# A change to a kernel

A Trainium2 kernel in raw Bass. Each change is traced through the code before it is run; then its result is given, and at the end why.

## The inputs

From the reference program:

~~~python
kernel_name = 'mk_adaln_ffn_d2_seqx_r4_cb9d26'
~~~

The reference program's inputs, by name, type and shape:

~~~text
x: float32 [4, 512, 256]
cond_8: float32 [4, 8]
L0_cond_weight: float32 [8, 256, 256]
L0_cond_mask: float32 [256, 256]
L0_cond_bias: float32 [256]
L0_ffn_router_w: float32 [8, 256]
L0_ffn_expert_weights: float32 [8, 256, 256]
L1_cond_W_base: float32 [256, 256]
L1_cond_b_base: float32 [256]
L1_cond_As: float32 [8, 16, 256]
L1_cond_Bs: float32 [8, 256, 16]
L1_ffn_gate_w: float32 [256, 8]
L1_ffn_exp_gate: float32 [8, 256, 352]
L1_ffn_exp_up: float32 [8, 256, 352]
L1_ffn_exp_down: float32 [8, 352, 256]
L1_ffn_sh_gate: float32 [2, 256, 352]
L1_ffn_sh_up: float32 [2, 256, 352]
L1_ffn_sh_down: float32 [2, 352, 256]
~~~

## The kernel

This version passes the check below. Parts that the changes do not touch are left out, as marked.

~~~python
from contextlib import ExitStack
import concourse.bass as bass
from concourse import mybir
ALU = mybir.AluOpType
ACT = mybir.ActivationFunctionType
AX = mybir.AxisListType
F32 = mybir.dt.float32
F16 = mybir.dt.float16
I32 = mybir.dt.int32
P = 128
HI, LO = 0, 1
PASSES = ((HI, HI), (LO, HI), (HI, LO))
SWB = 64.0
SH0 = SWB
SX = 8.0
SW = 64.0
SWC = 32.0
SH1 = SX * SWC
SA = 512.0
LORA_SCALE = 2.0
EPS_TOPK = 1e-6
FAR = 1e30
def build_program(nc, cond_row, cond_er, xT, x, wc, mask, bias0, router, w0, wbase, bias1, lora_a, lora_b,
                  gate, w1, out):
    _, KT, N = xT.shape
    D = KT * P
    B = cond_er.shape[1]
    G = wc.shape[1]
    E = gate.shape[2]
    S = N // B
    NT = N // P
    TPB = S // P
    PAIRS = E // 2
    PW = 2 * D
    NEXP, WE = w1.shape[1:]
    FT = 3
    F = (WE - FT * D) // (2 * KT)
    FS = [min(P, F - P * f) for f in range(FT)]
    SHARED = NEXP - E
    FLAT = NEXP * WE
    NP = NT
    PIECE = FLAT // NP
    K_TOP = 2
    TILES = (N * K_TOP + E * (P - 1)) // P
    PAD = E // 2
    LOOPS = (TILES - 5) // 2
    TWO = NT // 2
    UN = SHARED * B
    EARLY = B + 1
    YR = 8
    w1_flat = w1.rearrange("p e w -> p (e w)")
    slot_rows = nc.dram_tensor("slot_rows", (TILES * P, 2 * D), F16).ap()
    slot_out = nc.dram_tensor("slot_out", (TILES * P, D), F32).ap()
    with ExitStack() as ctx:
        def sb(name, shape, dt, where=ctx):
            return where.enter_context(nc.sbuf_tensor(name, shape, dt))
        def sem(name):
            return ctx.enter_context(nc.semaphore(name))
        def flat(ap):
            return ap.rearrange("p a b -> p (a b)")
        xs = sb("xs", [P, NT, 2, KT, P], F16)
        hs = sb("hs", [P, 2, KT, N], F16)
        x1 = sb("x1", [P, NT, D], F32)
        w1s = sb("w1s", [P, 2, FLAT], F16)
# ... lines 65 to 67 left out
        ycol = sb("ycol", [P, B * G], F32)
# ... lines 69 to 72 left out
        ident16 = sb("ident16", [P, P], F16)
        before = sb("before", [P, P], F16)
        ones16 = sb("ones16", [P, P], F16)
        zrow = sb("zrow", [P, 2 * D], F16)
        rank_e = sb("rank_e", [P, E], F32)
        tile_no = sb("tile_no", [1, TILES, E], F32)
        t1 = sb("t1", [P, NT, E], F32)
# ... lines 80 to 90 left out
        base = sb("base", [P, E], F32)
        idx = sb("idx", [P, 2, NT], I32)
        tef = sb("tef", [1, TILES], F32)
        te = sb("te", [1, TILES], I32)
        te4 = sb("te4", [1, LOOPS, 4], I32)
        exp_warm = sb("exp_warm", [1, 1], F32)
        l0 = ExitStack()
        w0s = sb("w0s", [P, 2, KT, E * D], F16, l0)
        first = ExitStack()
        wbs = sb("wbs", [P, B, 2, KT, D], F16, first)
        mask_in = sb("mask_in", [P, KT * D], F32, first)
        wacc = sb("wacc", [P, B, KT * D], F32, first)
        first.close()
        second = ExitStack()
# ... lines 105 to 112 left out
        sil = sb("sil", [P, 2, S], F32)
        prod = sb("prod", [P, 2, S], F32)
        acts = sb("acts", [P, 2, FT, 2, S], F16)
        rows = sb("rows", [P, 2, 2 * D], F16)
        rT = sb("rT", [P, 2, 2, KT, P], F16)
        ract = sb("ract", [P, 2, 2, F], F16)
        aT = sb("aT", [P, 2, FT, 2, P], F16)
        yb = sb("yb", [P, 2, D], F32)
        yg = sb("yg", [P, YR, K_TOP, D], F32)
        wc_in = x1[:].rearrange("p a b -> p (a b)").rearrange("p (g w) -> p g w", g=G)
        w0_in = [w1s[:, hl, FLAT - (n + 1) * 2 * KT * PW:FLAT - n * 2 * KT * PW].bitcast(F32)
                 .rearrange("p (k w) -> p k w", k=KT) for hl in range(2) for n in range(2)]
# ... lines 125 to 127 left out
        diag = w1s[:, HI, diag_at:diag_at + 2 * 2 * G * P].bitcast(F32).rearrange("p (b g m) -> p b g m", b=2, g=G)
        bank = [ctx.enter_context(nc.psum_tensor(f"bank{i}", [P, 512], F32)) for i in range(8)]
        bank16 = [b[:].bitcast(F16) for b in bank]
# ... lines 131 to 135 left out
        sm = {n: sem(n) for n in names}
        s_wc = [sem(f"s_wc{c}") for c in range(4)]
        s_xin = [sem(f"s_xin{c}") for c in range(B)]
        s_w0in = [sem(f"s_w0in{c}") for c in range(PAIRS)]
        s_piece = [sem(f"s_piece{c}") for c in range(NP)]
        s_row = [sem(f"s_row{c}") for c in range(2)]
        s_yst = [sem(f"s_yst{c}") for c in range(2)]
        s_yg = [sem(f"s_yg{c}") for c in range(YR)]
        SMALL = 16 * 5
        block = ctx.enter_context(nc.Block())
        def w_gu(hl, e, k, g, f):
            o = e * WE + k * 2 * F + g * F + f * P
            return w1s[:, hl, o:o + FS[f]]
# ... lines 149 to 155 left out
        def turned():
            return bank[6][:, 0:2 * D].rearrange("p (t k n) -> p t k n", t=2, k=KT)
        def known(i):
            return not isinstance(i, int) or 0 <= i < TILES
        def again(i):
            return not isinstance(i, int) or i >= 2
        def landed(i, par):
            return i * 8 + (16 - 8 * par)
        def run_tiles(eng, step, ahead):
            for s in range(-2, 3):
                step(s, s % 2)
            pairs = (TILES - 3 - ahead) // 2
            with eng.Fori(0, pairs) as j:
                step(j * 2 + 3, 1)
                step(j * 2 + 4, 0)
            for s in range(3 + 2 * pairs, TILES + 1):
                step(s, s % 2)
        @block.sync
        def _(sp):
# ... lines 175 to 183 left out
            for c in range(B):
                sp.dma_start(x_in[c], xT[:, :, c * S:(c + 1) * S]).then_inc(s_xin[c], 16)
                sp.dma_start(w0_in[c], w0[:, :, c * PW:(c + 1) * PW]).then_inc(s_w0in[c], 16)
            sp.wait_ge(sm["s_wacc"], 2)
            sp.wait_ge(sm["s_wbp"], 1)
            sp.dma_start(x1[:], x).then_inc(sm["s_xm"], 16)
            sp.wait_ge(sm["s_hlo"], B * KT)
            sp.wait_ge(sm["s_xlo"], B)
            sp.dma_start(la[:], lora_a).then_inc(sm["s_lw"], 16)
            sp.dma_start(lb[:], lora_b).then_inc(sm["s_lw"], 16)
            sp.dma_start(wb_in[:], wbase).then_inc(sm["s_lw"], 16)
            for i in range(NP):
# ... lines 196 to 198 left out
                if i == 3:
                    sp.wait_ge(sm["s_const"], 1)
                    sp.dma_start(slot_rows.rearrange("(i p) w -> p i w", p=P),
                                 zrow[:].unsqueeze(1).to_broadcast([P, TILES, 2 * D])).then_inc(sm["s_zero"], 16)
            def load(i, par):
                sp.dma_start(rows[:, par], slot_rows[bass.ds(i * P, P), :]).then_inc(s_row[par], 16)
            def step(s, par):
                if known(s + 4):
                    sp.wait_ge(sm["s_ra"], s + 3)
                    load(s + 4, par)
                if known(s - 1):
                    sp.wait_ge(sm["s_ry"], s)
                    sp.dma_start(slot_out[bass.ds((s - 1) * P, P), :], yb[:, 1 - par]).then_inc(s_yst[1 - par], 16)
            sp.wait_ge(sm["s_scat"], 16 * K_TOP * NT)
            load(0, 0)
            load(1, 1)
            run_tiles(sp, step, 4)
            for t in range(0, NT, 2):
                sp.wait_ge(sm["s_acc"], (UN - B) * TPB + t + 2)
                sp.wait_ge(sm["s_cmb"], (t + 2) * K_TOP)
                sp.dma_start(out[:, t:t + 2], x1[:, t:t + 2]).then_inc(sm["s_out"], 16)
            sp.wait_ge(sm["s_out"], 16 * TWO)
        @block.gpsimd
        def _(pool):
            done = [0]
            def link(ins):
                done[0] += 1
                ins.then_inc(sm["s_pool"], 1)
                pool.wait_ge(sm["s_pool"], done[0])
            link(nc.gpsimd.memset(ident[:], 0.0))
            link(nc.gpsimd.affine_select(out=ident[:], in_=ident[:], compare_op=ALU.not_equal, fill=1.0, base=0,
                                         pattern=[[-1, P]], channel_multiplier=1))
            nc.gpsimd.memset(zrow[:], 0.0)
            nc.gpsimd.iota(rank_e[:], [[-1, E]], base=E, channel_multiplier=0, allow_small_or_imprecise_dtypes=True)
            nc.gpsimd.iota(tile_no[:], [[1, TILES], [0, E]], base=0, channel_multiplier=0,
                           allow_small_or_imprecise_dtypes=True)
# ... lines 235 to 251 left out
            for i in range(NP):
                pool.wait_ge(sm["s_pcsc"], i + 1)
                nc.gpsimd.tensor_tensor(w1s[:, LO, i * PIECE:(i + 1) * PIECE], piece[:, i % 2],
                                        w1s[:, HI, i * PIECE:(i + 1) * PIECE], ALU.subtract).then_inc(sm["s_pclo"], 1)
            pool.wait_ge(sm["s_zero"], 16)
            pool.wait_ge(sm["s_idx"], 1)
            pool.wait_ge(sm["s_rows"], NT)
            for t in range(NT):
                for k in range(K_TOP):
                    pool.indirect_dma_start(slot_rows, bass.IndirectOffsetOnAxis(idx[:, k, t:t + 1], 0),
                                            xs[:, t].rearrange("p a k n -> p (a k n)"), None).then_inc(sm["s_scat"], 16)
            pool.wait_ge(s_yst[0], 16 * ((TILES + 1) // 2))
            pool.wait_ge(s_yst[1], 16 * (TILES // 2))
            for t in range(NT):
                if t >= YR:
                    pool.wait_ge(sm["s_cmb"], (t - YR + 1) * K_TOP)
                for k in range(K_TOP):
                    pool.indirect_dma_start(yg[:, t % YR, k], None, slot_out,
                                            bass.IndirectOffsetOnAxis(idx[:, k, t:t + 1], 0)).then_inc(s_yg[t % YR], 16)
        @block.scalar
        def _(act):
            def h_hi(layer, c):
                for o in range(KT):
                    i = layer * B * KT + c * KT + o
                    act.wait_ge(sm["s_h"], i + 1)
                    nc.scalar.activation(hs[:, HI, o, c * S:(c + 1) * S], bank[4 + i % 2][:], ACT.Identity,
                                         bias=b_sc[:, layer, o:o + 1]).then_inc(sm["s_hhi"], 1)
            def x_hi(c):
                act.wait_ge(s_xin[c], 16)
                nc.scalar.activation(chunk(c, HI), x_in[c].rearrange("p k (t n) -> p k t n", n=P),
                                     ACT.Copy).then_inc(sm["s_xhi"], 1)
            def wb_hi(b):
                act.wait_ge(sm["s_wacc"], b + 1)
                nc.scalar.activation(flat(wbs[:, b, HI]), wacc[:, b], ACT.Copy).then_inc(sm["s_wbhi"], 1)
            def w0_hi(j):
                act.wait_ge(s_w0in[j], 16)
                nc.scalar.activation(w0s[:, HI, :, j * PW:(j + 1) * PW], w0_in[j], ACT.Copy,
                                     scale=SW).then_inc(sm["s_w0hi"], 1)
                act.wait_ge(sm["s_w0hi"], j + 1)
                nc.scalar.activation(w0_in[j], w0_in[j], ACT.Copy, scale=SW).then_inc(sm["s_w0sc"], 1)
# ... lines 292 to 297 left out
            act.wait_ge(sm["s_small"], SMALL)
            nc.scalar.activation(rs[:, :, HI], rin[:], ACT.Copy, scale=SW).then_inc(sm["s_rsp"], 1)
            x_hi(0)
            x_hi(1)
            wb_hi(0)
            wb_hi(1)
            x_hi(2)
            wb_hi(2)
            h_hi(0, 0)
            wb_hi(3)
            x_hi(3)
            h_hi(0, 1)
            w0_hi(0)
            h_hi(0, 2)
            w0_hi(1)
            h_hi(0, 3)
            nc.scalar.activation(exp_warm[:], ident[0:1, 0:1], ACT.Exp)
            def exps(n, tiles, scale):
                act.wait_ge(sm["s_exq"], n + 1)
                nc.scalar.activation(ex[:, tiles], ex[:, tiles], ACT.Exp, scale=scale).then_inc(sm["s_exp"], 1)
            exps(0, slice(0, NT // 2), 1.0 / (SH0 * SW))
            w0_hi(2)
            w0_hi(3)
            act.wait_ge(sm["s_xm"], 16)
            act.wait_ge(sm["s_r0"], 1)
            def add_bias(t):
                nc.scalar.activation(x1[:, t], x1[:, t], ACT.Identity, bias=BIAS[:, t:t + 1]).then_inc(sm["s_bias"], 1)
            def tr_hi(m):
                act.wait_ge(sm["s_tr"], m + 1)
                nc.scalar.activation(xs[:, 2 * m:2 * m + 2, HI], turned(), ACT.Copy, scale=SX).then_inc(sm["s_trhi"], 1)
            def copy_rows(c, tiles=(0, TPB - 1)):
                for t in range(c * TPB + tiles[0], c * TPB + tiles[1] + 1):
                    act.wait_ge(sm["s_rt"], t + 1)
                    nc.scalar.activation(xs[:, t].rearrange("p a k n -> p (a k n)"), bank16[4 + t % 2][:, 0:2 * D],
                                         ACT.Copy).then_inc(sm["s_rows"], 1)
            def split_piece(i):
                act.wait_ge(s_piece[i], 16)
# ... lines 335 to 361 left out
            def shared_act(i):
                u, f = i // FT, i % FT
                M = FS[f]
# ... lines 365 to 387 left out
            def step(s, par):
                i, q = s + 1, 1 - par
                if known(i):
                    act.wait_ge(sm["s_rg"], i + 1)
                    if again(i):
                        act.wait_ge(sm["s_rprod"], i - 1)
                    nc.scalar.activation(sil[:, q, 0:F], bank[2 * q][:, 0:F], ACT.Silu,
                                         scale=1.0 / (SH1 * SW)).then_inc(sm["s_rsil"], 1)
                    act.wait_ge(sm["s_rprod"], i + 1)
                    if again(i):
                        act.wait_ge(sm["s_rc"], i - 1)
                    nc.scalar.activation(ract[:, q, HI], prod[:, q, 0:F], ACT.Copy).then_inc(sm["s_rhi"], 1)
                i = s - 1
                if known(i):
                    act.wait_ge(sm["s_rd"], i + 1)
                    if again(i):
                        act.wait_ge(s_yst[q], landed(i - 2, q))
                    nc.scalar.activation(yb[:, q], bank[6 + q][:, 0:D], ACT.Copy).then_inc(sm["s_ry"], 1)
            act.wait_ge(sm["s_prod"], EARLY * FT)
            run_tiles(act, step, 1)
            act.wait_ge(sm["s_rprod"], TILES)
            for i in range(EARLY * FT, UN * FT):
                shared_act(i)
        @block.vector
        def _(dve):
            done = [0]
            def link(ins):
                done[0] += 1
                ins.then_inc(sm["s_dve"], 1)
                dve.wait_ge(sm["s_dve"], done[0])
            def h_lo(layer, c):
                for o in range(KT):
                    i = layer * B * KT + c * KT + o
                    dve.wait_ge(sm["s_hhi"], i + 1)
                    nc.vector.scalar_tensor_tensor(hs[:, LO, o, c * S:(c + 1) * S], bank[4 + i % 2][:],
                                                   b_sc[:, layer, o:o + 1], hs[:, HI, o, c * S:(c + 1) * S],
                                                   ALU.add, ALU.subtract).then_inc(sm["s_hlo"], 1)
            def masked(b):
                src = wacc[:, b] if b < 2 else bank[4 + b][:]
                if b == 2:
                    dve.wait_ge(sm["s_wbp"], 1)
                nc.vector.scalar_tensor_tensor(wacc[:, b], src, SWB, mask_in[:], ALU.mult,
                                               ALU.mult).then_inc(sm["s_wacc"], 1)
            def wb_lo(b):
                dve.wait_ge(sm["s_wbhi"], b + 1)
                nc.vector.tensor_tensor(flat(wbs[:, b, LO]), wacc[:, b], flat(wbs[:, b, HI]),
                                        ALU.subtract).then_inc(sm["s_wblo"], 1)
# ... lines 435 to 454 left out
            wb_lo(0)
            dve.wait_ge(sm["s_rsp"], 1)
            nc.vector.scalar_tensor_tensor(rs[:, :, LO].rearrange("p a k e -> p a (k e)"),
                                           rin[:].rearrange("p a k e -> p a (k e)"), SW,
                                           rs[:, :, HI].rearrange("p a k e -> p a (k e)"),
                                           ALU.mult, ALU.subtract).then_inc(sm["s_rsp"], 1)
            masked(2)
            wb_lo(1)
            masked(3)
            wb_lo(2)
            h_lo(0, 0)
# ... lines 466 to 479 left out
            def largest(tiles):
                top(lg[:, tiles], M1, oh1, tiles)
                nc.vector.tensor_tensor(ex[:, tiles], lg[:, tiles], each(M1, tiles), ALU.subtract).then_inc(sm["s_exq"], 1)
            def second(tiles):
                link(nc.vector.scalar_tensor_tensor(t2[:, tiles], oh1[:, tiles], -FAR, lg[:, tiles], ALU.mult, ALU.add))
                top(t2[:, tiles], M2, oh2, tiles)
                link(nc.vector.tensor_tensor(t1[:, tiles], oh1[:, tiles], oh2[:, tiles], ALU.add))
            def shares0(half, tiles):
                dve.wait_ge(sm["s_exp"], half + 1)
                link(nc.vector.tensor_tensor(t1[:, tiles], ex[:, tiles], t1[:, tiles], ALU.mult))
                link(nc.vector.tensor_reduce(S2[:, tiles], t1[:, tiles], AX.X, ALU.add))
                link(nc.vector.tensor_reduce(SUM[:, tiles], ex[:, tiles], AX.X, ALU.add))
                link(nc.vector.scalar_tensor_tensor(S2[:, tiles], SUM[:, tiles], EPS_TOPK, S2[:, tiles], ALU.mult, ALU.add))
                link(nc.vector.reciprocal(REC[:, tiles], S2[:, tiles]))
                link(nc.vector.tensor_scalar(REC[:, tiles], REC[:, tiles], 1.0 / (SH0 * SW), None, ALU.mult))
                link(nc.vector.tensor_tensor(coef[:, tiles], t1[:, tiles], each(REC, tiles), ALU.mult))
                link(nc.vector.tensor_tensor(t1[:, tiles], t1[:, tiles], coef[:, tiles], ALU.mult))
                link(nc.vector.tensor_reduce(S2[:, tiles], t1[:, tiles], AX.X, ALU.add))
                link(nc.vector.reciprocal(SUM[:, tiles], SUM[:, tiles]))
                nc.vector.scalar_tensor_tensor(BIAS[:, tiles], S2[:, tiles], SH0 * SW, SUM[:, tiles], ALU.mult,
                                               ALU.mult).then_inc(sm["s_r0"], 1)
            def take_logits(layer, half, tiles):
                dve.wait_ge(sm["s_log"], 4 if layer else half + 1)
                at = bank[6 + layer][:, tiles.start * E:tiles.stop * E].rearrange("p (t e) -> p t e", e=E)
                ins = nc.vector.tensor_copy(lg[:, tiles], at)
                ins.then_inc(sm["s_lg"], 1)
                dve.wait_ge(sm["s_lg"], 2 * layer + half + 1)
            HALVES = [slice(0, NT // 2), slice(NT // 2, NT)]
            ALL = slice(0, NT)
            dve.wait_ge(sm["s_const"], 1)
            take_logits(0, 0, HALVES[0])
            h_lo(0, 2)
            largest(HALVES[0])
            h_lo(0, 3)
            second(HALVES[0])
            take_logits(0, 1, HALVES[1])
            shares0(0, HALVES[0])
            def tr_lo(m):
                dve.wait_ge(sm["s_trhi"], m + 1)
                nc.vector.scalar_tensor_tensor(xs[:, 2 * m:2 * m + 2, LO], turned(), SX, xs[:, 2 * m:2 * m + 2, HI],
                                               ALU.mult, ALU.subtract).then_inc(sm["s_trlo"], 1)
# ... lines 521 to 577 left out
            def slots():
                rank = bank[6][:, 0:NT * E].rearrange("p (t e) -> p t e", t=NT)
                dve.wait_ge(sm["s_rank"], 1)
                link(nc.vector.tensor_scalar(cnt[:], bank[6][:, NT * E:NT * E + E], float(P - 1), None, ALU.add))
                link(nc.vector.tensor_scalar(cnt[:], cnt[:], 7, None, ALU.arith_shift_right))
                link(nc.vector.tensor_copy(scan[:, 0, PAD:], cnt[:]))
                for i, d in enumerate((1, 2, 4)):
                    a, b = scan[:, i % 2], scan[:, (i + 1) % 2]
                    link(nc.vector.tensor_tensor(b[:, PAD:], a[:, PAD:], a[:, PAD - d:PAD - d + E], ALU.add))
                upto = scan[:, 1, PAD:]
                link(nc.vector.tensor_tensor(base[:], upto, cnt[:], ALU.subtract))
                link(nc.vector.scalar_tensor_tensor(t2[:], per_expert(base[:]), float(P), rank, ALU.mult, ALU.add))
                link(nc.vector.tensor_tensor(t1[:], oh1[:], t2[:], ALU.mult))
                link(nc.vector.tensor_reduce(W1, t1[:], AX.X, ALU.add))
                link(nc.vector.tensor_tensor(t1[:], oh2[:], t2[:], ALU.mult))
                link(nc.vector.tensor_reduce(W2, t1[:], AX.X, ALU.add))
                nc.vector.tensor_copy(idx[:], st[:, 7:9]).then_inc(sm["s_idx"], 1)
# ... lines 595 to 604 left out
            def shared_dve(i):
                u, f = i // FT, i % FT
                M = FS[f]
# ... lines 608 to 621 left out
            def accumulate(u, combined=0):
                if combined:
                    dve.wait_ge(sm["s_cmb"], combined * K_TOP)
                for q in range(TPB):
                    i = u * TPB + q
                    t = (u % B) * TPB + q
                    dve.wait_ge(sm["s_dn"], i + 1)
                    nc.vector.scalar_tensor_tensor(x1[:, t], down_bank(u, q)[:, 0:D], 1.0 / (SA * SW), x1[:, t],
                                                   ALU.mult, ALU.add).then_inc(sm["s_acc"], 1)
            def combine(tiles, units):
                dve.wait_ge(sm["s_acc"], units * TPB)
                for t in tiles:
                    dve.wait_ge(s_yg[t % YR], 16 * K_TOP * (t // YR + 1))
                    for k, w in enumerate((W1, W2)):
                        if k:
                            dve.wait_ge(sm["s_cmb"], t * K_TOP + k)
                        nc.vector.scalar_tensor_tensor(x1[:, t], yg[:, t % YR, k], w[:, t:t + 1], x1[:, t],
                                                       ALU.mult, ALU.add).then_inc(sm["s_cmb"], 1)
            for i in range(EARLY * FT):
                shared_dve(i)
                if i == 2:
                    take_logits(1, 0, ALL)
                    largest(ALL)
                if i == 3:
                    second(ALL)
                    nc.vector.tensor_copy(sel16[:, NT:], t1[:]).then_inc(sm["s_sel"], 1)
                if i >= FT and i % FT == 2:
                    accumulate(i // FT - 1)
                if i == 5:
                    slots()
                if i == 6:
                    tile_experts()
            accumulate(EARLY - 1)
            def step(s, par):
                i, q = s - 1, 1 - par
                if known(i):
                    dve.wait_ge(sm["s_rc"], i + 1)
                    if again(i):
                        dve.wait_ge(sm["s_rd"], i - 1)
                    n = FT - 1
                    nc.vector.tensor_copy(aT[:, q, 0:n].rearrange("p f a n -> p (f a n)").bitcast(F32),
                                          bank[5][:, 0:n * P])
                    nc.vector.tensor_copy(aT[0:FS[n], q, n].rearrange("p a n -> p (a n)").bitcast(F32),
                                          bank[5][0:FS[n], n * P:FT * P]).then_inc(sm["s_rcx"], 1)
                i = s + 2
                if known(i):
                    dve.wait_ge(sm["s_ra"], i + 1)
                    if again(i):
                        dve.wait_ge(sm["s_ru"], i - 1)
                    nc.vector.tensor_copy(rT[:, par].rearrange("p a k n -> p (a k n)").bitcast(F32),
                                          bank[4][:, 0:D]).then_inc(sm["s_rx"], 1)
                i = s + 1
                if known(i):
                    dve.wait_ge(sm["s_ru"], i + 1)
                    dve.wait_ge(sm["s_rsil"], i + 1)
                    nc.vector.scalar_tensor_tensor(prod[:, q, 0:F], bank[2 * q + 1][:, 0:F], SA / (SH1 * SW),
                                                   sil[:, q, 0:F], ALU.mult, ALU.mult).then_inc(sm["s_rprod"], 1)
                    dve.wait_ge(sm["s_rhi"], i + 1)
                    nc.vector.tensor_tensor(ract[:, q, LO], prod[:, q, 0:F], ract[:, q, HI],
                                            ALU.subtract).then_inc(sm["s_rlo"], 1)
# ... lines 682 to 684 left out
            START = EARLY * FT + 2
# ... lines 686 to 697 left out
        def _(pe):
# ... lines 699 to 704 left out
            for g in range(G):
                if g % 2 == 0:
                    pe.wait_ge(s_wc[g // 2], 16)
                for b in range(2):
                    pe.wait_ge(sm["s_diag"], 2 * g + b + 1)
                    mm = nc.tensor.matmul(bank[6 + b][:], diag[:, b, g], wc_in[:, g], start=(g == 0), stop=(g == G - 1))
            mm.then_inc(sm["s_wbp"], 1)
            def project(layer, c):
                w = wbs if layer == 0 else wls
                for o in range(KT):
                    i = layer * B * KT + c * KT + o
                    if i >= 2:
                        pe.wait_ge(sm["s_hlo"], i - 1)
                    group(bank[4 + i % 2][:].rearrange("p (t n) -> p t n", n=P),
                          [(w[:, c, a, k, o * P:(o + 1) * P], xs[:, c * TPB:(c + 1) * TPB, b, k])
                           for k in range(KT) for a, b in PASSES], "s_h")
            def logits(layer, c):
                pe.wait_ge(sm["s_hlo"], (layer * B + c + 1) * KT)
                for t in range(c * TPB, (c + 1) * TPB):
                    mm = group(bank[6 + layer][:, t * E:(t + 1) * E],
                               [(hs[:, a, k, t * P:(t + 1) * P], rs[:, layer, b, k, :])
                                for k in range(KT) for a, b in PASSES])
                if c % 2 == 1:
                    mm.then_inc(sm["s_log"], 1)
            for c in range(B):
                pe.wait_ge(sm["s_xlo"], c + 1)
                pe.wait_ge(sm["s_wblo"], c + 1)
                project(0, c)
                if c >= 1:
                    if c == 1:
                        pe.wait_ge(sm["s_rsp"], 2)
                        pe.wait_ge(sm["s_wacc"], 3)
                    if c == 3:
                        pe.wait_ge(sm["s_lg"], 1)
                    logits(0, c - 1)
            logits(0, B - 1)
            def lora(b):
                pe.wait_ge(sm["s_lbw"], b + 1)
                if b >= 1:
                    pe.wait_ge(sm["s_wlf"], b)
                for k in range(KT):
                    mm = nc.tensor.matmul(bank[7][:, k * D:(k + 1) * D], la[:, k * P:(k + 1) * P], lbw[:, b % 2],
                                          start=True, stop=True)
                mm.then_inc(sm["s_lora"], 1)
            def transposes(m):
                pe.wait_ge(sm["s_comb"], (m + 1) * 2 * E)
                if m == 0:
                    pe.wait_ge(sm["s_lg"], 2)
                else:
                    pe.wait_ge(sm["s_trlo"], m)
                for a in range(2):
                    for k in range(KT):
                        o = (a * KT + k) * P
                        mm = nc.tensor.transpose(bank[6][:, o:o + P], x1[:, 2 * m + a, k * P:(k + 1) * P], ident[:])
                mm.then_inc(sm["s_tr"], 1)
# ... lines 760 to 775 left out
            for m in range(TWO):
                for j in range(PAIRS):
# ... lines 778 to 783 left out
                        t = 2 * m + a
                        group(bank[n % 4][:], [(hs[:, x, k, t * P:(t + 1) * P], w0s[:, y, k, j * PW:(j + 1) * PW])
                                               for k in range(KT) for x, y in PASSES], "s_ffn")
                    if j == 0 and m < B:
                        lora(m)
                    if j == 1 and m >= 1:
                        transposes(m - 1)
# ... lines 791 to 801 left out
            def down(u, parts=(range(FT),)):
                e = u // B
                for part in parts:
                    pe.wait_ge(sm["s_alo"], u * FT + part[-1] + 1)
                    for q in range(TPB):
                        i = u * TPB + q
                        if part[0] == 0:
                            if u == 0 and q >= 2:
                                pe.wait_ge(sm["s_acc"], i - 1)
                            if u == 1:
                                pe.wait_ge(sm["s_acc"], min(i - 1, TPB))
                                pe.wait_ge(sm["s_idx"], 1)
                            if u >= 2:
                                pe.wait_ge(sm["s_acc"], i + 1 - TPB)
                        for f in part:
                            for n, (a, b) in enumerate(PASSES):
                                mm = nc.tensor.matmul(down_bank(u, q)[:, 0:D],
                                                      acts[0:FS[f], u % 2, f, a, q * P:(q + 1) * P], w_dn(b, e, f),
                                                      start=(f == 0 and n == 0), stop=(f == FT - 1 and n == 2))
                        if part[-1] == FT - 1:
                            mm.then_inc(sm["s_dn"], 1)
            LAST = (range(FT - 1), range(FT - 1, FT))
            def gate_up(i):
                u, f = i // FT, i % FT
                c, e = u % B, u // B
                if i % (B * FT) == 0:
                    pe.wait_ge(sm["s_pclo"], -(-(e + 1) * WE // PIECE))
                if i >= 2:
                    pe.wait_ge(sm["s_prod"], i - 1)
                else:
                    pe.wait_ge(sm["s_comb"], NT * E - 4 + 4 * i)
                for g in range(2):
                    mm = group(bank[2 * (i % 2) + g][0:FS[f]], [(w_gu(a, e, k, g, f), hs[:, b, k, c * S:(c + 1) * S])
                                                               for k in range(KT) for a, b in PASSES])
                mm.then_inc(sm["s_gu"], 1)
            def ranks():
# ... lines 838 to 843 left out
                for t in range(NT, 2 * NT):
                    mm = nc.tensor.matmul(bank[6][:, NT * E:NT * E + E], ones16[:], sel[:, t * E:(t + 1) * E],
                                          start=(t == NT), stop=(t == 2 * NT - 1))
                mm.then_inc(sm["s_rank"], 1)
            for i in range(EARLY * FT):
                gate_up(i)
                if i == 0:
                    transposes(TWO - 1)
                if i == 1:
# ... lines 853 to 860 left out
                if i >= FT and i % FT == 2:
                    if i == FT + 2:
                        pe.wait_ge(sm["s_rows"], NT)
                    down(i // FT - 1)
            down(EARLY - 1, LAST)
            def experts(ap):
                return nc.values_load_multi_w_load_instructions(
                    ap, engines=(nc.tensor.engine,), min_val=SHARED * WE, max_val=(NEXP - 1) * WE,
                    skip_runtime_bounds_check_because="the table's entries are clamped where it is made")[1]
            def step(s, par, down_at, gate_at):
                q = 1 - par
                i = s + 2
                if known(i):
                    pe.wait_ge(s_row[par], landed(i, par))
                    if isinstance(i, int) and i == 1:
                        pe.wait_ge(sm["s_rx"], i)
                    for a in range(2):
                        for k in range(KT):
                            o = (a * KT + k) * P
                            mm = nc.tensor.transpose(bank16[4][:, o:o + P], rows[:, par, o:o + P], ident16[:])
                    mm.then_inc(sm["s_ra"], 1)
                i = s - 1
                if known(i):
                    pe.wait_ge(sm["s_rcx"], i + 1)
                    if again(i):
                        pe.wait_ge(sm["s_ry"], i - 1)
                    group(bank[6 + q][:, 0:D],
                          [(aT[0:FS[f], q, f, a], w1s[0:FS[f], b, bass.ds(down_at + (KT * 2 * F + f * D), D)])
                           for f in range(FT) for a, b in PASSES], "s_rd")
                i = s
                if known(i):
                    pe.wait_ge(sm["s_rlo"], i + 1)
                    for f in range(FT):
                        for a in range(2):
                            o = (2 * f + a) * P
                            mm = nc.tensor.transpose(bank16[5][0:FS[f], o:o + P],
                                                     ract[:, par, a, f * P:f * P + FS[f]], ident16[:])
                    mm.then_inc(sm["s_rc"], 1)
                i = s + 2
                if known(i):
                    pe.wait_ge(sm["s_rx"], i + 1)
                    for g, done in enumerate(("s_rg", "s_ru")):
                        group(bank[2 * par + g][:, 0:F],
                              [(rT[:, par, a, k], w1s[:, b, bass.ds(gate_at + (k * 2 + g) * F, F)])
                               for k in range(KT) for a, b in PASSES], done)
            pe.wait_ge(sm["s_acc"], EARLY * TPB)
            pe.wait_ge(sm["s_idx"], 2)
            places = experts(te[0:1, 0:5])
            for s in range(-2, 3):
                step(s, s % 2, places[s - 1] if s >= 1 else None, places[s + 2])
            with pe.Fori(0, LOOPS) as j:
# ... lines 912 to 914 left out
            places = experts(te[0:1, TILES - 3:TILES])
            for s in range(3 + 2 * LOOPS, TILES + 1):
                step(s, s % 2, places[s - 1 - (TILES - 3)], None)
            pe.wait_ge(sm["s_rcx"], TILES)
            pe.wait_ge(sm["s_rprod"], TILES)
            for i in range(EARLY * FT, UN * FT):
                gate_up(i)
                if i % FT == 2 and i // FT - 1 >= EARLY:
                    down(i // FT - 1)
            down(UN - 1, LAST)
def kernel(x, cond_8, L0_cond_weight, L0_cond_mask, L0_cond_bias, L0_ffn_router_w, L0_ffn_expert_weights,
# ... lines 926 to 930 left out
    Bb, S, D = x.shape
    N, KT = Bb * S, D // P
    E, R, _ = L1_cond_As.shape
    F = L1_ffn_exp_gate.shape[2]
# ... lines 935 to 967 left out
    aps = {n: nc.dram_tensor(n, a.shape, mybir.dt.from_np(a.dtype), kind="ExternalInput").ap()
           for n, a in ins.items()}
    out = nc.dram_tensor("out", (P, N // P, D), F32, kind="ExternalOutput").ap()
# ... lines 971 to 974 left out
~~~

## The check

Each version is built for the chip and then run in the instruction-level simulator with its race detector on. The run must end, and the outputs must be finite and agree with the reference within bounds. A version can fail by a data race, a semaphore race, a deadlock, NaN or inf, wrong values, a read of memory that it has not written, or a refusal by the build. The simulator fills memory that was never written with NaN and refuses most reads of bytes that still belong to an earlier tile.

## Change 1, to the kernel above

~~~diff
--- before.py
+++ after.py
@@ -47,10 +47,11 @@
     TWO = NT // 2
     UN = SHARED * B
     EARLY = B + 1
-    YR = 8
+    G2 = G - 3
+    ROW = 2 * D + 2
     w1_flat = w1.rearrange("p e w -> p (e w)")
-    slot_rows = nc.dram_tensor("slot_rows", (TILES * P, 2 * D), F16).ap()
-    slot_out = nc.dram_tensor("slot_out", (TILES * P, D), F32).ap()
+    slot_rows = nc.dram_tensor("slot_rows", (TILES * P, ROW), F16).ap()
+    results = nc.dram_tensor("results", (P + K_TOP * N, D), F32).ap()
     with ExitStack() as ctx:
         def sb(name, shape, dt, where=ctx):
             return where.enter_context(nc.sbuf_tensor(name, shape, dt))
@@ -58,7 +59,7 @@
             return ctx.enter_context(nc.semaphore(name))
         def flat(ap):
             return ap.rearrange("p a b -> p (a b)")
-        xs = sb("xs", [P, NT, 2, KT, P], F16)
+        xrow = sb("xrow", [P, NT, ROW], F16)
         hs = sb("hs", [P, 2, KT, N], F16)
         x1 = sb("x1", [P, NT, D], F32)
         w1s = sb("w1s", [P, 2, FLAT], F16)
@@ -73,7 +74,7 @@
         ident16 = sb("ident16", [P, P], F16)
         before = sb("before", [P, P], F16)
         ones16 = sb("ones16", [P, P], F16)
-        zrow = sb("zrow", [P, 2 * D], F16)
+        zrow = sb("zrow", [P, ROW], F16)
         rank_e = sb("rank_e", [P, E], F32)
         tile_no = sb("tile_no", [1, TILES, E], F32)
         t1 = sb("t1", [P, NT, E], F32)
@@ -94,6 +95,8 @@
         te = sb("te", [1, TILES], I32)
         te4 = sb("te4", [1, LOOPS, 4], I32)
         exp_warm = sb("exp_warm", [1, 1], F32)
+        xs = xrow[:, :, 0:2 * D].rearrange("p t (a k n) -> p t a k n", a=2, k=KT)
+        place = xrow[:, :, 2 * D:ROW].bitcast(I32)
         l0 = ExitStack()
         w0s = sb("w0s", [P, 2, KT, E * D], F16, l0)
         first = ExitStack()
@@ -113,12 +116,13 @@
         sil = sb("sil", [P, 2, S], F32)
         prod = sb("prod", [P, 2, S], F32)
         acts = sb("acts", [P, 2, FT, 2, S], F16)
-        rows = sb("rows", [P, 2, 2 * D], F16)
+        rows = sb("rows", [P, 2, ROW], F16)
         rT = sb("rT", [P, 2, 2, KT, P], F16)
         ract = sb("ract", [P, 2, 2, F], F16)
         aT = sb("aT", [P, 2, FT, 2, P], F16)
         yb = sb("yb", [P, 2, D], F32)
-        yg = sb("yg", [P, YR, K_TOP, D], F32)
+        yg = sb("yg", [P, 2, K_TOP, TPB, D], F32)
+        ids = sb("ids", [P, 2], I32)
         wc_in = x1[:].rearrange("p a b -> p (a b)").rearrange("p (g w) -> p g w", g=G)
         w0_in = [w1s[:, hl, FLAT - (n + 1) * 2 * KT * PW:FLAT - n * 2 * KT * PW].bitcast(F32)
                  .rearrange("p (k w) -> p k w", k=KT) for hl in range(2) for n in range(2)]
@@ -139,8 +143,9 @@
         s_w0in = [sem(f"s_w0in{c}") for c in range(PAIRS)]
         s_piece = [sem(f"s_piece{c}") for c in range(NP)]
         s_row = [sem(f"s_row{c}") for c in range(2)]
-        s_yst = [sem(f"s_yst{c}") for c in range(2)]
-        s_yg = [sem(f"s_yg{c}") for c in range(YR)]
+        s_ids = [sem(f"s_ids{c}") for c in range(2)]
+        s_put = [sem(f"s_put{c}") for c in range(2)]
+        s_yg = [sem(f"s_yg{c}") for c in range(B)]
         SMALL = 16 * 5
         block = ctx.enter_context(nc.Block())
         def w_gu(hl, e, k, g, f):
@@ -184,11 +189,10 @@
             for c in range(B):
                 sp.dma_start(x_in[c], xT[:, :, c * S:(c + 1) * S]).then_inc(s_xin[c], 16)
                 sp.dma_start(w0_in[c], w0[:, :, c * PW:(c + 1) * PW]).then_inc(s_w0in[c], 16)
-            sp.wait_ge(sm["s_wacc"], 2)
+            sp.wait_ge(sm["s_wacc"], 3)
             sp.wait_ge(sm["s_wbp"], 1)
             sp.dma_start(x1[:], x).then_inc(sm["s_xm"], 16)
-            sp.wait_ge(sm["s_hlo"], B * KT)
-            sp.wait_ge(sm["s_xlo"], B)
+            sp.wait_ge(sm["s_h"], B * KT)
             sp.dma_start(la[:], lora_a).then_inc(sm["s_lw"], 16)
             sp.dma_start(lb[:], lora_b).then_inc(sm["s_lw"], 16)
             sp.dma_start(wb_in[:], wbase).then_inc(sm["s_lw"], 16)
@@ -199,20 +203,31 @@
                 if i == 3:
                     sp.wait_ge(sm["s_const"], 1)
                     sp.dma_start(slot_rows.rearrange("(i p) w -> p i w", p=P),
-                                 zrow[:].unsqueeze(1).to_broadcast([P, TILES, 2 * D])).then_inc(sm["s_zero"], 16)
+                                 zrow[:].unsqueeze(1).to_broadcast([P, TILES, ROW])).then_inc(sm["s_zero"], 16)
             def load(i, par):
                 sp.dma_start(rows[:, par], slot_rows[bass.ds(i * P, P), :]).then_inc(s_row[par], 16)
             def step(s, par):
                 if known(s + 4):
                     sp.wait_ge(sm["s_ra"], s + 3)
                     load(s + 4, par)
-                if known(s - 1):
-                    sp.wait_ge(sm["s_ry"], s)
-                    sp.dma_start(slot_out[bass.ds((s - 1) * P, P), :], yb[:, 1 - par]).then_inc(s_yst[1 - par], 16)
+                if known(s):
+                    if again(s):
+                        sp.wait_ge(s_put[par], landed(s - 2, par))
+                    sp.dma_start(ids[:, par:par + 1].bitcast(F16),
+                                 slot_rows[bass.ds(s * P, P), 2 * D:ROW]).then_inc(s_ids[par], 16)
             sp.wait_ge(sm["s_scat"], 16 * K_TOP * NT)
             load(0, 0)
             load(1, 1)
             run_tiles(sp, step, 4)
+            sp.wait_ge(s_put[0], 16 * ((TILES + 1) // 2))
+            sp.wait_ge(s_put[1], 16 * (TILES // 2))
+            for c in range(B):
+                if c >= 2:
+                    sp.wait_ge(sm["s_cmb"], (c - 1) * TPB * K_TOP)
+                for k in range(K_TOP):
+                    at = P + k * N + c * S
+                    sp.dma_start(yg[:, c % 2, k], results[at:at + S, :].rearrange("(t p) d -> p t d", p=P)
+                                 ).then_inc(s_yg[c], 16)
             for t in range(0, NT, 2):
                 sp.wait_ge(sm["s_acc"], (UN - B) * TPB + t + 2)
                 sp.wait_ge(sm["s_cmb"], (t + 2) * K_TOP)
@@ -228,7 +243,9 @@
             link(nc.gpsimd.memset(ident[:], 0.0))
             link(nc.gpsimd.affine_select(out=ident[:], in_=ident[:], compare_op=ALU.not_equal, fill=1.0, base=0,
                                          pattern=[[-1, P]], channel_multiplier=1))
-            nc.gpsimd.memset(zrow[:], 0.0)
+            nc.gpsimd.memset(zrow[:, 0:2 * D], 0.0)
+            nc.gpsimd.iota(zrow[:, 2 * D:ROW].bitcast(I32), [[0, 1]], base=0, channel_multiplier=1)
+            nc.gpsimd.iota(place, [[P, NT], [0, 1]], base=P, channel_multiplier=1)
             nc.gpsimd.iota(rank_e[:], [[-1, E]], base=E, channel_multiplier=0, allow_small_or_imprecise_dtypes=True)
             nc.gpsimd.iota(tile_no[:], [[1, TILES], [0, E]], base=0, channel_multiplier=0,
                            allow_small_or_imprecise_dtypes=True)
@@ -255,19 +272,23 @@
                                         w1s[:, HI, i * PIECE:(i + 1) * PIECE], ALU.subtract).then_inc(sm["s_pclo"], 1)
             pool.wait_ge(sm["s_zero"], 16)
             pool.wait_ge(sm["s_idx"], 1)
-            pool.wait_ge(sm["s_rows"], NT)
-            for t in range(NT):
-                for k in range(K_TOP):
+            for k in range(K_TOP):
+                if k:
+                    pool.wait_ge(sm["s_scat"], 16 * NT)
+                    link(nc.gpsimd.iota(place, [[P, NT], [0, 1]], base=P + N, channel_multiplier=1))
+                for t in range(NT):
+                    if not k:
+                        pool.wait_ge(sm["s_rows"], t + 1)
                     pool.indirect_dma_start(slot_rows, bass.IndirectOffsetOnAxis(idx[:, k, t:t + 1], 0),
-                                            xs[:, t].rearrange("p a k n -> p (a k n)"), None).then_inc(sm["s_scat"], 16)
-            pool.wait_ge(s_yst[0], 16 * ((TILES + 1) // 2))
-            pool.wait_ge(s_yst[1], 16 * (TILES // 2))
-            for t in range(NT):
-                if t >= YR:
-                    pool.wait_ge(sm["s_cmb"], (t - YR + 1) * K_TOP)
-                for k in range(K_TOP):
-                    pool.indirect_dma_start(yg[:, t % YR, k], None, slot_out,
-                                            bass.IndirectOffsetOnAxis(idx[:, k, t:t + 1], 0)).then_inc(s_yg[t % YR], 16)
+                                            xrow[:, t], None).then_inc(sm["s_scat"], 16)
+            for i in range(TILES):
+                q = i % 2
+                if i >= 1:
+                    pool.wait_ge(s_put[1 - q], landed(i - 1, 1 - q))
+                pool.wait_ge(s_ids[q], landed(i, q))
+                pool.wait_ge(sm["s_ry"], i + 1)
+                pool.indirect_dma_start(results, bass.IndirectOffsetOnAxis(ids[:, q:q + 1], 0),
+                                        yb[:, q], None).then_inc(s_put[q], 16)
         @block.scalar
         def _(act):
             def h_hi(layer, c):
@@ -302,21 +323,21 @@
             wb_hi(0)
             wb_hi(1)
             x_hi(2)
+            x_hi(3)
             wb_hi(2)
             h_hi(0, 0)
             wb_hi(3)
-            x_hi(3)
+            w0_hi(0)
             h_hi(0, 1)
-            w0_hi(0)
+            w0_hi(1)
             h_hi(0, 2)
-            w0_hi(1)
+            w0_hi(2)
             h_hi(0, 3)
             nc.scalar.activation(exp_warm[:], ident[0:1, 0:1], ACT.Exp)
             def exps(n, tiles, scale):
                 act.wait_ge(sm["s_exq"], n + 1)
                 nc.scalar.activation(ex[:, tiles], ex[:, tiles], ACT.Exp, scale=scale).then_inc(sm["s_exp"], 1)
             exps(0, slice(0, NT // 2), 1.0 / (SH0 * SW))
-            w0_hi(2)
             w0_hi(3)
             act.wait_ge(sm["s_xm"], 16)
             act.wait_ge(sm["s_r0"], 1)
@@ -328,7 +349,7 @@
             def copy_rows(c, tiles=(0, TPB - 1)):
                 for t in range(c * TPB + tiles[0], c * TPB + tiles[1] + 1):
                     act.wait_ge(sm["s_rt"], t + 1)
-                    nc.scalar.activation(xs[:, t].rearrange("p a k n -> p (a k n)"), bank16[4 + t % 2][:, 0:2 * D],
+                    nc.scalar.activation(xrow[:, t, 0:2 * D], bank16[4 + t % 2][:, 0:2 * D],
                                          ACT.Copy).then_inc(sm["s_rows"], 1)
             def split_piece(i):
                 act.wait_ge(s_piece[i], 16)
@@ -401,7 +422,7 @@
                 if known(i):
                     act.wait_ge(sm["s_rd"], i + 1)
                     if again(i):
-                        act.wait_ge(s_yst[q], landed(i - 2, q))
+                        act.wait_ge(s_put[q], landed(i - 2, q))
                     nc.scalar.activation(yb[:, q], bank[6 + q][:, 0:D], ACT.Copy).then_inc(sm["s_ry"], 1)
             act.wait_ge(sm["s_prod"], EARLY * FT)
             run_tiles(act, step, 1)
@@ -423,9 +444,7 @@
                                                    b_sc[:, layer, o:o + 1], hs[:, HI, o, c * S:(c + 1) * S],
                                                    ALU.add, ALU.subtract).then_inc(sm["s_hlo"], 1)
             def masked(b):
-                src = wacc[:, b] if b < 2 else bank[4 + b][:]
-                if b == 2:
-                    dve.wait_ge(sm["s_wbp"], 1)
+                src = bank[7][:] if b == 3 else wacc[:, b]
                 nc.vector.scalar_tensor_tensor(wacc[:, b], src, SWB, mask_in[:], ALU.mult,
                                                ALU.mult).then_inc(sm["s_wacc"], 1)
             def wb_lo(b):
@@ -458,8 +477,16 @@
                                            rin[:].rearrange("p a k e -> p a (k e)"), SW,
                                            rs[:, :, HI].rearrange("p a k e -> p a (k e)"),
                                            ALU.mult, ALU.subtract).then_inc(sm["s_rsp"], 1)
+            wb_lo(1)
+            for g in range(G2, G):
+                y = ycol[:, 2 * G + g:2 * G + g + 1]
+                if g == G2:
+                    link(nc.vector.tensor_scalar(wacc[:, 2], wc_in[:, g], y, None, ALU.mult))
+                else:
+                    link(nc.vector.scalar_tensor_tensor(wacc[:, 2], wc_in[:, g], y, wacc[:, 2], ALU.mult, ALU.add))
+            dve.wait_ge(sm["s_wbp"], 1)
+            link(nc.vector.tensor_tensor(wacc[:, 2], wacc[:, 2], bank[6][:], ALU.add))
             masked(2)
-            wb_lo(1)
             masked(3)
             wb_lo(2)
             h_lo(0, 0)
@@ -510,10 +537,10 @@
             take_logits(0, 0, HALVES[0])
             h_lo(0, 2)
             largest(HALVES[0])
+            second(HALVES[0])
             h_lo(0, 3)
-            second(HALVES[0])
+            shares0(0, HALVES[0])
             take_logits(0, 1, HALVES[1])
-            shares0(0, HALVES[0])
             def tr_lo(m):
                 dve.wait_ge(sm["s_trhi"], m + 1)
                 nc.vector.scalar_tensor_tensor(xs[:, 2 * m:2 * m + 2, LO], turned(), SX, xs[:, 2 * m:2 * m + 2, HI],
@@ -631,25 +658,25 @@
             def combine(tiles, units):
                 dve.wait_ge(sm["s_acc"], units * TPB)
                 for t in tiles:
-                    dve.wait_ge(s_yg[t % YR], 16 * K_TOP * (t // YR + 1))
+                    c, q = t // TPB, t % TPB
+                    dve.wait_ge(s_yg[c], 16 * K_TOP)
                     for k, w in enumerate((W1, W2)):
                         if k:
                             dve.wait_ge(sm["s_cmb"], t * K_TOP + k)
-                        nc.vector.scalar_tensor_tensor(x1[:, t], yg[:, t % YR, k], w[:, t:t + 1], x1[:, t],
+                        nc.vector.scalar_tensor_tensor(x1[:, t], yg[:, c % 2, k, q], w[:, t:t + 1], x1[:, t],
                                                        ALU.mult, ALU.add).then_inc(sm["s_cmb"], 1)
             for i in range(EARLY * FT):
                 shared_dve(i)
                 if i == 2:
                     take_logits(1, 0, ALL)
                     largest(ALL)
-                if i == 3:
                     second(ALL)
                     nc.vector.tensor_copy(sel16[:, NT:], t1[:]).then_inc(sm["s_sel"], 1)
                 if i >= FT and i % FT == 2:
                     accumulate(i // FT - 1)
+                if i == 4:
+                    slots()
                 if i == 5:
-                    slots()
-                if i == 6:
                     tile_experts()
             accumulate(EARLY - 1)
             def step(s, par):
@@ -706,8 +733,10 @@
                 if g % 2 == 0:
                     pe.wait_ge(s_wc[g // 2], 16)
                 for b in range(2):
-                    pe.wait_ge(sm["s_diag"], 2 * g + b + 1)
-                    mm = nc.tensor.matmul(bank[6 + b][:], diag[:, b, g], wc_in[:, g], start=(g == 0), stop=(g == G - 1))
+                    if b == 1 or g < G2:
+                        pe.wait_ge(sm["s_diag"], 2 * g + b + 1)
+                        mm = nc.tensor.matmul(bank[6 + b][:], diag[:, b, g], wc_in[:, g], start=(g == 0),
+                                              stop=(g == (G - 1 if b else G2 - 1)))
             mm.then_inc(sm["s_wbp"], 1)
             def project(layer, c):
                 w = wbs if layer == 0 else wls
@@ -730,14 +759,11 @@
                 pe.wait_ge(sm["s_xlo"], c + 1)
                 pe.wait_ge(sm["s_wblo"], c + 1)
                 project(0, c)
-                if c >= 1:
-                    if c == 1:
-                        pe.wait_ge(sm["s_rsp"], 2)
-                        pe.wait_ge(sm["s_wacc"], 3)
-                    if c == 3:
-                        pe.wait_ge(sm["s_lg"], 1)
+                if c == 1:
+                    pe.wait_ge(sm["s_rsp"], 2)
+                    pe.wait_ge(sm["s_wacc"], 3)
+                if c == 1 or c == 2:
                     logits(0, c - 1)
-            logits(0, B - 1)
             def lora(b):
                 pe.wait_ge(sm["s_lbw"], b + 1)
                 if b >= 1:
@@ -784,7 +810,11 @@
                         t = 2 * m + a
                         group(bank[n % 4][:], [(hs[:, x, k, t * P:(t + 1) * P], w0s[:, y, k, j * PW:(j + 1) * PW])
                                                for k in range(KT) for x, y in PASSES], "s_ffn")
-                    if j == 0 and m < B:
+                    if m == 0 and j == 1:
+                        pe.wait_ge(sm["s_lg"], 1)
+                        logits(0, 2)
+                        logits(0, 3)
+                    if m < B and j == (m == 0):
                         lora(m)
                     if j == 1 and m >= 1:
                         transposes(m - 1)
@@ -845,7 +875,14 @@
                     mm = nc.tensor.matmul(bank[6][:, NT * E:NT * E + E], ones16[:], sel[:, t * E:(t + 1) * E],
                                           start=(t == NT), stop=(t == 2 * NT - 1))
                 mm.then_inc(sm["s_rank"], 1)
+            def experts(ap):
+                return nc.values_load_multi_w_load_instructions(
+                    ap, engines=(nc.tensor.engine,), min_val=SHARED * WE, max_val=(NEXP - 1) * WE,
+                    skip_runtime_bounds_check_because="the table's entries are clamped where it is made")[1]
             for i in range(EARLY * FT):
+                if i == EARLY * FT - 1:
+                    pe.wait_ge(sm["s_idx"], 2)
+                    places = experts(te[0:1, 0:5])
                 gate_up(i)
                 if i == 0:
                     transposes(TWO - 1)
@@ -863,10 +900,6 @@
                         pe.wait_ge(sm["s_rows"], NT)
                     down(i // FT - 1)
             down(EARLY - 1, LAST)
-            def experts(ap):
-                return nc.values_load_multi_w_load_instructions(
-                    ap, engines=(nc.tensor.engine,), min_val=SHARED * WE, max_val=(NEXP - 1) * WE,
-                    skip_runtime_bounds_check_because="the table's entries are clamped where it is made")[1]
             def step(s, par, down_at, gate_at):
                 q = 1 - par
                 i = s + 2
@@ -904,8 +937,6 @@
                               [(rT[:, par, a, k], w1s[:, b, bass.ds(gate_at + (k * 2 + g) * F, F)])
                                for k in range(KT) for a, b in PASSES], done)
             pe.wait_ge(sm["s_acc"], EARLY * TPB)
-            pe.wait_ge(sm["s_idx"], 2)
-            places = experts(te[0:1, 0:5])
             for s in range(-2, 3):
                 step(s, s % 2, places[s - 1] if s >= 1 else None, places[s + 2])
             with pe.Fori(0, LOOPS) as j:
@@ -915,10 +946,14 @@
             places = experts(te[0:1, TILES - 3:TILES])
             for s in range(3 + 2 * LOOPS, TILES + 1):
                 step(s, s % 2, places[s - 1 - (TILES - 3)], None)
+                if s == TILES - 2:
+                    gate_up(EARLY * FT)
             pe.wait_ge(sm["s_rcx"], TILES)
-            pe.wait_ge(sm["s_rprod"], TILES)
             for i in range(EARLY * FT, UN * FT):
-                gate_up(i)
+                if i > EARLY * FT:
+                    if i == EARLY * FT + 1:
+                        pe.wait_ge(sm["s_rprod"], TILES)
+                    gate_up(i)
                 if i % FT == 2 and i // FT - 1 >= EARLY:
                     down(i // FT - 1)
             down(UN - 1, LAST)
~~~

### Trace

1. The hunks in order.
- `YR` and `slot_out` go. `G2 = G - 3`, `ROW = 2 * D + 2` and `results` arrive.
- `xs` becomes a view of `xrow`, with `place` as its int32 tail. `zrow` and `rows` widen to `ROW`. `yg` is reshaped and `ids` is new.
- `s_yst` and the old `s_yg` give way to `s_ids`, `s_put` and `s_yg[B]`.
- SP: `x1` load waits `s_wacc` 3; the `la`/`lb`/`wb_in` loads wait `s_h`; `ids` loads replace output stores; `yg` loads are new.
- Pool: three iotas, scatter in k-major order, a scatter of each result tile.
- ACT: `x_hi(3)` and `w0_hi` move earlier; `yb` reuse waits `s_put`.
- DVE: `wacc[:, 2]` is partly summed there; `second`, `slots` and `tile_experts` move earlier; `take_logits(0, 1)` moves later.
- PE: bank 6 takes fewer diag matmuls, logits 2 and 3 move into the layer-0 FFN, `experts` and one `gate_up` move earlier.

2. Sizes. The layouts suggest B=4, S=512, D=256, KT=2, E=8, NT=16. `TILES` = (4096+1016)//128 = 39 and `LOOPS` = 17. `ROW` is 514 f16, or 1028 bytes, so the tail at byte 1024 is 4-byte aligned and every stride is a whole number of int32. `yg` was 8·2·1024 = 16 KiB and is 2·2·4·1024 = 16 KiB. Growth elsewhere is about 64+4+8 bytes plus `ids`, so no sum is needed.

3. Who writes the tail? `place` gets P + 128t + p, and later P + N + 128t + p. `zrow` gets p. The printed producer is Pool, before the setup that ends in `s_const`. DVE waits `s_const` before the work leading to `s_idx`, and Pool waits `s_idx` before scattering. For k=1, `wait_ge(s_scat, 16 * NT)` is 256, the exact total of all DMAs issued so far, so no partial counts pass it. The iota is then linked.

4. Are all `results` rows written before being read? The (k, token) pairs give rows 128..4223, each once. Padding slots give 0..127 by partition, so indices are unique within one DMA, as the Trainium skill page on DMA requires. Across tiles padding rows repeat, and `wait_ge(s_put[1 - q], landed(i - 1, 1 - q))` serializes them. SP waits 16·20 and 16·19 before reading, matching 20 even and 19 odd tiles.

5. `ids` reuse. Tile 0: `landed(0,0)` = 16. Tile 1: 8+8 = 16. Tile 2: 32. SP loads tile s after `s_put[par]` reaches `landed(s-2)`, and that scatter itself waited for `s_ids`. One load per semaphore is in flight. SP's loop covers s=3..34 and the tail 35..39; `known(39)` is false. All 39 are loaded.

6. Is there a cycle through SP? At step s it waits for put s-2, which needs `s_ry` = s-1, produced at PE and ACT step s-1. PE there transposes tile s+1, whose rows were loaded at SP step s-3. No cycle. `yb[q]` is rewritten only after `s_put[q]` for i-2.

7. `yg` by chunk: c=2 waits `s_cmb` 8 and c=3 waits 16, exactly the combines of chunks 0 and 1. Each `s_yg[c]` is read at its full 32. Rows `(t p)` match token order.

8. Bank 6 early on: PE sums g=0..4 and DVE sums g=5..7 from `wc_in`, using `ycol` offset 2G for batch 2. `s_wbp` rides the last matmul, and matmuls complete in order. Every dependent DVE write is linked. Logits write bank 6 after `s_wacc` 3, which follows the bank read. The `x1` load also waits for 3, so `wc_in` is no longer read. `masked(3)` reads bank 7 after the same `s_wbp` wait.

9. The removed `s_hlo` and `s_xlo` waits on SP: `s_h` = 8 comes after PE waited `s_xlo` 4 and `s_wblo` 4, so x, `wacc`, mask and `wbs` uses are done. `h_lo` touches banks, `b_sc` and `hs`, none printed as part of `first`.

10. The moved logits. `take_logits(0,0)` needs `s_log` 1 from `logits(0,1)`, issued before `project(0,3)`. At m=0, j=1 only four groups have gone to banks 0..3, so no combine should be needed. `logits(0,3)` needs `h_lo(0,3)`, which needs no later PE work. `shares0(0)` needs `exps(0)`, after `h_hi(0,3)`. Then `take_logits(0,1)` gets `s_log` 2. `lora(0)` follows, since `j == (m == 0)` selects j=1.

11. `slots()` at DVE i=4 now precedes `accumulate(0)` at i=5, while `down(0)` on PE at i=5 waits `s_acc` for q=2. Could `ranks` sit behind `down(0)`? The call is in the omitted 853 to 860, ahead of `down` within the iteration. A call at i up to 5 closes it; a call at i=6 would deadlock. The exact index is unseen and is not guessed.

12. `places` loads at i=14 after `s_idx` 2, which `tile_experts` at DVE i=5 gives without needing that PE point.

13. Early `gate_up(15)` writes banks 2 and 3 after step 37. The last tile there is 37, and step 37 waited `s_rlo` 38, after both its SiLU and product reads. Tile 38 uses banks 0 and 1, guarded by `s_rprod` 39 before `gate_up(16)`.

14. ACT reorder: the moved `x_hi` and `w0_hi` calls wait on DMA and on ACT itself, so no cycle forms. `rows` transposes still read columns 0..511. Int32 values below 4224 seen as f16 halves are finite.

15. Forecast: no printed line fails. The riskiest new access is the repeated padding rows in `results`, closed by the `s_put[1 - q]` wait. The residual risk is the unseen place of `ranks` against the earlier `slots`, which would be a deadlock.

Verdict before the run: it passes the check (chance of passing: 77 in 100).

### Result

The version passed the check.

## Why change 1 passed

A near version failed with a data race:

~~~text
RaceCondition: Single-core race (core 0)
WRITE(results) without proper synchronization with prior op WRITE(results) that updates s_put1 to 304, but this WRITE only waited on s_put1 >= 288. Both are SDMA packets (numbered per (queue, engine) ring, over the whole run, in the order their producers registered them): prior is packet #69 on SWDGE queue 0 (qPoolDynamic) engine 0; current is packet #70 on SWDGE queue 0 (qPoolDynamic) engine 0: same ring (engine 0), but no packet from #69 up to (not including) #70 carries DMB or WB, and a bit on the later packet itself orders nothing before it. Remedy: DMB or WB on the earlier packet (or one  [cut]
[cut]
~~~

From that version to this one:

~~~diff
--- before.py
+++ after.py
@@ -284,4 +284,6 @@
             for i in range(TILES):
                 q = i % 2
+                if i >= 1:
+                    pool.wait_ge(s_put[1 - q], landed(i - 1, 1 - q))
                 pool.wait_ge(s_ids[q], landed(i, q))
                 pool.wait_ge(sm["s_ry"], i + 1)
~~~

The easiest place to break was `results`. Every padding slot of `slot_rows` keeps the index that `zrow` gave it, its partition p, so rows 0 to 127 can be written by several tiles. The line that keeps this right is `pool.wait_ge(s_put[1 - q], landed(i - 1, 1 - q))`.

The near version lacks it. There tile i waits on `s_ids` and `s_ry`, which reach back only to the scatters of tile i-2 (same `q`) and tile i-3. For tile 38, the inherited wait on the other parity is ACT's or SP's `landed(35, 1)` = 35·8+8 = 288. Tile 37's scatter raises `s_put1` to 37·8+8 = 304.

The message gives exactly those values, 304 against a wait of 288. The pair is therefore tile 37 and tile 38; that they meet in padding rows is likely, since the real rows are distinct. With the line, tile 38 waits for 304.

The rule comes from the message (same ring, nothing orders the later packet) and from the Trainium skill's DMA page: two DMAs on one queue are not ordered, only the completion semaphore orders them. The `yg` loads start at row P, so the contested rows are never read. The harm of that race on a chip was not run.

The trace in hindsight. The forecast was right. Step 4 decided it: it found the padding rows repeated across tiles and quoted the very wait whose absence gives the near version's race; step 15 named it again as the riskiest access.



Recounted: 39 tiles, `s_put` totals 320 and 304, `yg` at 16 KiB both ways, rows 128 to 4223, SP trips 3 to 34, and banks 2 and 3 for `gate_up(15)` all hold.

Step 11 rested on the unseen call of `ranks`; the pass settles that no deadlock follows. Steps 3, 9 and 12 leaned in part on left-out lines, namely the `s_const` setup, the buffers of `second` and the body of `tile_experts`. The pass settles these for the checker.

To carry over. When a change scatters through an index table whose padding entries repeat from one DMA to the next, check that each scatter waits for the full completion count of the scatter just before it, including the one on the other parity's semaphore; a shared queue does not order them.
